# A change to a kernel

A Trainium2 kernel in raw Bass. Each change is traced through the code before it is run; then its result is given, and at the end why.

## The inputs

The reference program's inputs, by name, type and shape:

~~~text
x: float32 [32, 256, 256]
ctx_1024: float32 [32, 77, 256]
mask_BxS2_bf0: bool [32, 77]
L0_xattn_W: float32 [256, 256]
L0_xattn_b: float32 [256]
L0_ffn_W_r: float32 [256, 256]
L0_ffn_W_k: float32 [256, 256]
L0_ffn_W_v: float32 [256, 256]
L0_ffn_mu_r: float32 [256]
L0_ffn_mu_k: float32 [256]
~~~

## The kernel

This version passes the check below. Parts that the changes do not touch are left out, as marked.

~~~python
import concourse.bass as bass
from concourse import mybir
from contextlib import ExitStack
def xattn_rwkv_ffn_kernel(nc, x, ctx, mask, W, b, W_r, W_k, W_v, mu_r, mu_k, out):
    f32, f32r, u8 = mybir.dt.float32, mybir.dt.float32r, mybir.dt.uint8
    ALU, ACT, AX = mybir.AluOpType, mybir.ActivationFunctionType, mybir.AxisListType
    B, L, D = x.shape
    K = ctx.shape[1]
    P = 128
    PAIRS = B // 2
    T = 2 * L // P
    TB = L // P
    N = 2 * L
    C = D // P
# ... lines 15 to 18 left out
    out_rows = out.rearrange("b (t p) d -> p (b t) d", p=P)
    ctx_rows = ctx.rearrange("b k d -> k b d")
    es = ExitStack()
    with es:
        def sb(name, shape, dt=f32):
            return es.enter_context(nc.sbuf_tensor(name, shape, dt))
        def sem(name):
            return es.enter_context(nc.semaphore(name))
# ... lines 27 to 42 left out
        mv = sb("mv", [P, 2 * T, 2])
        ve = sb("ve", [P, 2 * T])
        rstd = sb("rstd", [P, 2 * T])
# ... lines 46 to 55 left out
        psums = sb("psums", [P, T])
        rinv = sb("rinv", [P, T])
        probT = sb("probT", [K, N])
        x1_both = sb("x1", [P, 2, T, D])
        x1 = [x1_both[:, i, :, :] for i in range(2)]
        w_rows = x1_both[:, :, :, :].rearrange("p i (m c) d -> p (i m) c d", c=C)
        bn2 = sb("bn2", [P, T, 6])
        xn2 = sb("xn2", [P, T, D])
        z = sb("z", [P, C, 2, L + 1])
        mur_z = sb("mur_z", [P, C, N])
        muk_z = sb("muk_z", [P, C, N])
        mixr = sb("mixr", [P, C, N])
        mixr_hi = sb("mixr_hi", [P, C, N], f32r)
        mixr_lo = sb("mixr_lo", [P, C, N], f32r)
        mixk = sb("mixk", [P, C, N])
        mixk_hi = sb("mixk_hi", [P, C, N], f32r)
        mixk_lo = sb("mixk_lo", [P, C, N], f32r)
        kact = sb("kact", [P, C, N])
        kact_hi = sb("kact_hi", [P, C, N], f32r)
        kact_lo = sb("kact_lo", [P, C, N], f32r)
        th = sb("th", [P, T, D])
# ... lines 77 to 91 stand in the diff
        y_loaded = [sem("y_loaded0"), sem("y_loaded1")]
        stored = sem("stored")
        ident_ready, pool_const = sem("ident_ready"), sem("pool_const")
        wT_done, wT_hi_ready, wT_lo_ready = sem("wT_done"), sem("wT_hi_ready"), sem("wT_lo_ready")
        dve_const, table_loaded = sem("dve_const"), sem("table_loaded")
        xnT_done, yT_done = sem("xnT_done"), sem("yT_done")
        xp_done, yp_done = sem("xp_done"), sem("yp_done")
        score_done, probT_done, attn_done = sem("score_done"), sem("probT_done"), sem("attn_done")
        zT_done, k_done, r_done, kv_done = sem("zT_done"), sem("k_done"), sem("r_done"), sem("kv_done")
        xnT_hi_ready, yT_ready = sem("xnT_hi_ready"), sem("yT_ready")
        xp_ready, yp_ready = sem("xp_ready"), sem("yp_ready")
        krelu_ready, kact_ready, kact_hi_ready = sem("krelu_ready"), sem("kact_ready"), sem("kact_hi_ready")
        z_ready, muk_z_ready, mur_z_ready = sem("z_ready"), sem("muk_z_ready"), sem("mur_z_ready")
        mixr_hi_ready = sem("mixr_hi_ready")
        prob_ready, th_ready, probT_ready = sem("prob_ready"), sem("th_ready"), sem("probT_ready")
        x1_ready, bn2_ready, mv2_ready = sem("x1_ready"), sem("bn2_ready"), sem("mv2_ready")
        bn1_ready, mv1_ready, xn_ready = sem("bn1_ready"), sem("mv1_ready"), sem("xn_ready")
        sc_ready, nmx_ready, rinv_ready = sem("sc_ready"), sem("nmx_ready"), sem("rinv_ready")
        mixr_ready, mixr_lo_ready = sem("mixr_ready"), sem("mixr_lo_ready")
        mixk_ready, mixk_hi_ready = sem("mixk_ready"), sem("mixk_hi_ready")
        g_ready = sem("g_ready")
        xnT_lo_ready = sem("xnT_lo_ready")
# ... lines 114 to 120 stand in the diff
            return isinstance(p, int) and p == n
        def loop(eng, step):
            for u in range(2, LOOP[0]):
                step(u, u % 2)
            with eng.Fori(LOOP[0] // 2, LOOP[1] // 2) as i:
                for s in range(2):
# ... lines 127 to 132 stand in the diff
            def load_x(p, par):
                if some(p - 2):
                    sp.wait_ge(x_loaded[par], 8 * (p - par))
                sp.dma_start(X[:, bass.ds(T * p, T), :], x_rows[:, bass.ds(T * p, T), :]).then_inc(x_loaded[par], 16)
            def load_y(p, par):
                if some(p - 2):
                    sp.wait_ge(attn_done, 2 * (p - 2) + 2)
                sp.dma_start(y[par][:, :, :], ctx_rows[:, bass.ds(2 * p, 2), :]).then_inc(y_loaded[par], 16)
            def store(p):
                sp.wait_ge(res_ready, 2 * p + 2)
                sp.dma_start(out_rows[:, bass.ds(T * p, T), :], g[:, :, :]).then_inc(stored, 16)
            load_x(0, 0)
            load_x(1, 1)
            load_y(0, 0)
            with nc.allow_non_contiguous_dma(reason="three vectors of one value a partition"):
                sp.dma_start(bias_col[:, :], b.rearrange("(c p) -> p c", p=P)).then_inc(small_loaded, 16)
                for i, m in enumerate((mu_r, mu_k)):
                    sp.dma_start(mu[:, i, :], m.rearrange("(c p) -> p c", p=P)).then_inc(small_loaded, 16)
            load_x(2, 0)
            load_y(1, 1)
            load_x(3, 1)
            load_y(2, 0)
            def step(u, s):
                if not (at(u, PAIRS - 2)):
                    load_x(u + 2, s)
# ... lines 158 to 166 stand in the diff
            pool.memset(neg_half[:, :], -0.5).then_inc(pool_const, 1)
            pool.wait_ge(ident_ready, 1)
            pool.affine_select(out=ident[:, :], in_=ident[:, :], compare_op=ALU.not_equal, fill=1.0,
                               base=0, pattern=[[-1, P]], channel_multiplier=1).then_inc(ident_ready, 1)
            pool.memset(z[:, :, :, 0:1], 0.0).then_inc(pool_const, 1)
            pool.wait_ge(pool_const, 2)
            def mixr_low(p):
                pool.wait_ge(mixr_hi_ready, p + 1)
                if some(p - 1):
                    pool.wait_ge(r_done, 2 * p)
# ... lines 177 to 187 stand in the diff
                if first is not None:
                    pool.wait_ge(mv1_ready, first + 1)
                    if some(first - 1):
                        pool.wait_ge(xn_ready, first)
                if second is not None:
                    pool.wait_ge(mv2_ready, second + 1)
                pool.nop(nofuse=True)
                pool.tensor_scalar(ve[:, a:z_], mv[:, a:z_, 1], EPS, None, ALU.add).then_inc(ve_ready, 1)
                if second is not None:
                    pool.tensor_scalar(nm2[:, :], mv[:, 0:T, 0], -1.0, None, ALU.mult).then_inc(nm2_ready, 1)
                pool.wait_ge(ve_ready, n)
                pool.tensor_tensor(rstd[:, a:z_], ve[:, a:z_], neg_half[:, a:z_], ALU.pow).then_inc(done, 1)
            def norm2(p, x1, alone=None):
                pool.wait_ge(nm2_ready, p + 1)
                if alone:
                    pool.wait_ge(rstd2_ready, alone)
                else:
                    pool.wait_ge(rstd_ready, p + 3)
                if some(p - 1):
                    pool.wait_ge(zT_done, C * p)
                pool.nop(nofuse=True)
                for t in range(T):
                    i = pool.tensor_scalar(xn2[:, t, :], x1[:, t, :], nm2[:, t:t + 1],
                                           rstd[:, t:t + 1], ALU.add, ALU.mult)
                i.then_inc(xn2_ready, 1)
            inv_std(None, 0, 1)
            inv_std(None, 1, 2)
# ... lines 215 to 221 stand in the diff
                norm2(u - 1, x1[1 - s])
                mixk_low(u - 1)
            loop(pool, step)
            mixr_low(PAIRS - 3)
# ... lines 226 to 232 stand in the diff
        def _(act):
            for m, w in enumerate((W, W_r, W_k, W_v)):
                act.dma_start(w_rows[:, m, :, :], w.rearrange("(c p) d -> p c d", p=P)).then_inc(w_loaded[m], 16)
            act.dma_start(mask_u8[:, :], mask.rearrange("b k -> (b k)").partition_broadcast(P)).then_inc(small_loaded, 16)
            act.wait_ge(pool_const, 1)
            act.activation(sc[:, 0, 0:2 * T], neg_half[:, :], ACT.Copy).then_inc(table_loaded, 1)
            def weight_high(m):
                act.wait_ge(wT_done, m + 1)
                if m == XP:
                    act.activation(wT_xp[:, :, :], w_banks[XP], ACT.Copy).then_inc(wT_hi_ready, 1)
                act.activation(wT_hi[:, m, :, :], w_banks[m], ACT.Copy,
                               scale=0.5 if m == WV else 1.0).then_inc(wT_hi_ready, 1)
            def xn_high(p):
                if some(p - 1):
                    act.wait_ge(xp_done, C * p)
                for c in range(C):
                    act.wait_ge(xnT_done, C * p + c + 1)
                    act.activation(xnT_hi[:, c, :], fixed[:, c, :], ACT.Copy).then_inc(xnT_hi_ready, 1)
            def copy_yT(p):
                if some(p - 1):
                    act.wait_ge(yp_done, p)
                act.wait_ge(yT_done, p + 1)
                act.activation(yT[:, :, :], score_bank[:, 0:C * KP].rearrange("p (c k) -> p c k", c=C),
                               ACT.Copy).then_inc(yT_ready, 1)
            def relu_xp_yp(p, par):
                if some(p - 1):
                    act.wait_ge(score_done, p)
                for c in range(C):
                    act.wait_ge(xp_done, C * p + c + 1)
                    act.activation(xp[:, c, :], swap[par][:, c, :], ACT.Relu,
                                   bias=bias_col[:, c:c + 1]).then_inc(xp_ready, 1)
                act.wait_ge(yp_done, p + 1)
                for c in range(C):
                    act.activation(yp[:, c, :], key_bank[:, c * KP:(c + 1) * KP], ACT.Relu,
                                   bias=bias_col[:, c:c + 1]).then_inc(yp_ready, 1)
            def exponentials(p):
                act.wait_ge(nmx_ready, p + 1)
                if some(p - 1):
                    act.wait_ge(probT_done, p)
                for t in range(T):
                    i = act.activation(prob[:, t, :], sc[:, t, :], ACT.Exp, bias=nmx[:, t:t + 1],
                                       accum_out=psums[:, t:t + 1])
                i.then_inc(prob_ready, 1)
            def copy_probT(p):
                act.wait_ge(probT_done, p + 1)
                if some(p - 1):
                    act.wait_ge(attn_done, 2 * p)
# ... lines 280 to 286 stand in the diff
                    act.activation(z[:, c, :, 1:L + 1], bank2[:, c, :].rearrange("p (b l) -> p b l", b=2),
                                   ACT.Copy).then_inc(z_ready, 1)
                    act.activation(muk_z[:, c, :], bank2[:, c, :], ACT.Copy,
                                   scale=mu[:, 1, c:c + 1]).then_inc(muk_z_ready, 1)
            def scale_mur_z(p):
                if some(p - 1):
                    act.wait_ge(mixr_ready, p)
                act.wait_ge(z_ready, C * p + C)
# ... lines 295 to 305 stand in the diff
                    act.wait_ge(r_done, 2 * p)
# ... lines 307 to 329 stand in the diff
            xn_high(0)
            copy_yT(0)
            weight_high(WK)
            weight_high(WV)
            act.wait_ge(small_loaded, 64)
            relu_xp_yp(0, 0)
            xn_high(1)
            exponentials(0)
            copy_probT(0)
            copy_yT(1)
# ... lines 340 to 347 stand in the diff
            def step(u, s):
                mixr_high(u - 2)
                relu_xp_yp(u, s)
# ... lines 351 to 357 stand in the diff
                copy_yT(u + 1)
                mixk_high(u - 1)
                scale_mur_z(u - 1)
            loop(act, step)
            mixr_high(PAIRS - 3)
            relu_xp_yp(PAIRS - 1, 1)
# ... lines 364 to 385 stand in the diff
                dve.wait_ge(wT_hi_ready, m + 2)
                dve.scalar_tensor_tensor(wT_lo[:, m, :, :], w_banks[m].rearrange("p (c d) -> p c d", c=C),
                                         0.5 if m == WV else 1.0, wT_hi[:, m, :, :].bitcast(f32),
                                         ALU.mult, ALU.subtract).then_inc(wT_lo_ready, 1)
            def stats1(p, par):
                dve.wait_ge(x_loaded[par], 8 * (p - par) + 16)
                if some(p - 1):
                    dve.wait_ge(mv1_ready, p)
                for t in range(T):
                    dve.bn_stats(bn1[:, t, :], X[:, T * p + t, :]).then_inc(bn1_ready, 1)
            def aggregate1(p):
                if some(p - 1):
                    dve.wait_ge(rstd_ready, p)
                    dve.wait_ge(xn_ready, p)
                dve.wait_ge(bn1_ready, T * p + T)
                dve.nop(nofuse=True)
                for t in range(T):
                    i = dve.bn_aggr(mv[:, T + t, :], bn1[:, t, :])
                i.then_inc(mv1_ready, 1)
            def norm1(p):
                dve.wait_ge(rstd_ready, p + 1)
                if some(p - 1):
                    dve.wait_ge(xnT_done, C * p)
                for t in range(T):
                    i = dve.tensor_scalar(xn[:, t, :], X[:, T * p + t, :], mv[:, T + t, 0:1], rstd[:, T + t:T + t + 1],
                                          ALU.subtract, ALU.mult)
                i.then_inc(xn_ready, 1)
            def xn_low(p):
                for c in range(C):
                    dve.wait_ge(xnT_hi_ready, C * p + c + 1)
                    dve.tensor_tensor(xnT_lo[:, c, :], fixed[:, c, :], xnT_hi[:, c, :].bitcast(f32),
                                      ALU.subtract).then_inc(xnT_lo_ready, 1)
            def mask_scores(p):
                dve.wait_ge(score_done, p + 1)
                dve.tensor_tensor(sc[:, :, :].rearrange("p (b t) k -> p b t k", b=2),
                                  score_bank[:, 0:T * K].rearrange("p (b t k) -> p b t k", b=2, k=K),
                                  mask_bias[:, bass.ds(2 * p, 2), :].unsqueeze(2).to_broadcast([P, 2, TB, K]),
                                  ALU.add).then_inc(sc_ready, 1)
                dve.wait_ge(sc_ready, p + 1)
                dve.tensor_reduce(nmx[:, :], sc[:, :, :], AX.X, ALU.max, negate=True).then_inc(nmx_ready, 1)
# ... lines 426 to 432 stand in the diff
                elif some(p - 2):
                    dve.wait_ge(res_ready, 2 * (p - 1))
# ... lines 435 to 441 stand in the diff
                    dve.wait_ge(x1_ready, T * p + t + 1)
                    dve.bn_stats(bn2[:, t, :], x1[:, t, :]).then_inc(bn2_ready, 1)
                if before:
                    dve.wait_ge(rstd2_ready, before)
                elif some(p - 1):
                    dve.wait_ge(rstd_ready, p + 2)
                dve.wait_ge(bn2_ready, T * p + T)
                dve.nop(nofuse=True)
                for t in range(T):
                    i = dve.bn_aggr(mv[:, t, :], bn2[:, t, :])
                i.then_inc(mv2_ready, 1)
            def mix(o, half, mu_z):
                return lambda c: dve.scalar_tensor_tensor(
                    o[:, c, :].rearrange("p (b l) -> p b l", b=2), z[:, c, :, 0:L], one_minus_mu[:, half, c:c + 1],
# ... lines 456 to 466 stand in the diff
                dve.wait_ge(mur_z_ready, C * p + C)
# ... lines 468 to 498 stand in the diff
            stats1(1, 1)
            aggregate1(1)
            weight_low(XP)
            xn_low(0)
            weight_low(WR)
            weight_low(WK)
            weight_low(WV)
            norm1(1)
            stats1(2, 0)
            aggregate1(2)
            dve.wait_ge(small_loaded, 64)
            dve.tensor_scalar(one_minus_mu[:, :, :], mu[:, :, :], -1.0, 1.0, ALU.mult, ALU.add).then_inc(dve_const, 1)
            dve.tensor_scalar(mask_bias[:, :, :], mask_u8[:, :].rearrange("p (b k) -> p b k", k=K), -3e38, 3e38,
                              ALU.mult, ALU.mult).then_inc(dve_const, 1)
            dve.wait_ge(dve_const, 2)
            dve.wait_ge(pool_const, 2)
            dve.wait_ge(table_loaded, 1)
            xn_low(1)
# ... lines 517 to 533 stand in the diff
                mask_scores(u)
                kact_low(u - 2)
                norm1(u + 1)
                if not at(u, PAIRS - 2):
                    aggregate1(u + 2)
# ... lines 539 to 569 stand in the diff
            def three(o, st_hi, st_lo, mv_hi, mv_lo):
                for c in range(C):
                    pe.matmul(o, st_hi(c), mv_hi(c), start=(c == 0), stop=False)
                    pe.matmul(o, st_hi(c), mv_lo(c), start=False, stop=False)
                    i = pe.matmul(o, st_lo(c), mv_hi(c), start=False, stop=(c == C - 1))
                return i
            def transpose_weight(m):
                pe.wait_ge(w_loaded[m], 16)
                for ci in range(C):
                    for co in range(C):
                        i = pe.transpose(w_banks[m][:, ci * D + co * P:ci * D + (co + 1) * P],
                                         w_rows[:, m, co, ci * P:(ci + 1) * P], ident[:, :])
                i.then_inc(wT_done, 1)
            def transpose_xn(p):
                pe.wait_ge(xn_ready, p + 1)
                if some(p - 3):
                    pe.wait_ge(th_ready, 2 * (p - 3) + 2)
                elif some(p - 1):
                    pe.wait_ge(xnT_lo_ready, C * p)
                for c in range(C):
                    for t in range(T):
                        i = pe.transpose(fixed[:, c, t * P:(t + 1) * P], xn[:, t, c * P:(c + 1) * P], ident[:, :])
                    i.then_inc(xnT_done, 1)
            def transpose_y(p, par):
                pe.wait_ge(y_loaded[par], 8 * (p - par) + 16)
                if some(p - 1):
                    pe.wait_ge(sc_ready, p)
                for c in range(C):
                    for bk in range(2):
                        i = pe.transpose(score_bank[:, c * KP + bk * K:c * KP + (bk + 1) * K],
                                         y[par][:, bk, c * P:(c + 1) * P], ident[0:K, 0:K])
                i.then_inc(yT_done, 1)
            def project_x(p, par):
                if some(p - 3):
                    pe.wait_ge(g_ready, 2 * (p - 3) + 2)
                elif some(p - 2):
                    pe.wait_ge(x1_ready, T * (p - 1))
                elif some(p - 1):
# ... lines 608 to 611 left out
                for e in range(C):
                    three(swap[par][:, e, :], lambda c: wT_hi[:, XP, c, e * P:(e + 1) * P],
                          lambda c: wT_lo[:, XP, c, e * P:(e + 1) * P],
                          lambda c: xnT_hi[:, c, :], lambda c: xnT_lo[:, c, :]).then_inc(xp_done, 1)
            def project_y(p):
                if at(p, 0):
                    pe.wait_ge(wT_lo_ready, 4)
                pe.wait_ge(yT_ready, p + 1)
                for e in range(C):
                    for c in range(C):
                        i = pe.matmul(key_bank[:, e * KP:(e + 1) * KP], wT_xp[:, c, e * P:(e + 1) * P],
                                      yT[:, c, :], start=(c == 0), stop=(c == C - 1))
                i.then_inc(yp_done, 1)
            def scores(p):
                pe.wait_ge(xp_ready, C * p + C)
                pe.wait_ge(yp_ready, C * p + C)
                for t in range(T):
                    bk = t // TB
                    for c in range(C):
                        i = pe.matmul(score_bank[:, t * K:(t + 1) * K], xp[:, c, t * P:(t + 1) * P],
                                      yp[:, c, bk * K:(bk + 1) * K], start=(c == 0), stop=(c == C - 1))
                i.then_inc(score_done, 1)
            def transpose_prob(p):
                pe.wait_ge(prob_ready, p + 1)
# ... lines 636 to 647 stand in the diff
            def transpose_xn2(p, bank2):
                pe.wait_ge(xn2_ready, p + 1)
                for c in range(C):
                    for t in range(T):
# ... lines 652 to 677 stand in the diff
            transpose_weight(XP)
            transpose_weight(WR)
            transpose_xn(0)
            transpose_y(0, 0)
            transpose_weight(WK)
            transpose_weight(WV)
            project_x(0, 0)
            project_y(0)
            transpose_xn(1)
            scores(0)
# ... lines 688 to 744 stand in the diff
    import numpy as _np
    import concourse.bacc as _bacc
    from concourse import mybir as _mybir
    from concourse.bass_utils import run_bass_kernel_spmd as _run
    nc = _bacc.Bacc("TRN2", target_bir_lowering=False, num_devices=1)
    arrays, args = {}, []
    for name in _INS:
        a = _np.ascontiguousarray(inputs[name])
        arrays[f"in_{name}_dram"] = a
        args.append(nc.dram_tensor(f"in_{name}_dram", a.shape, _mybir.dt.from_np(a.dtype), kind="ExternalInput").ap())
    shape = tuple(inputs["x"].shape)
    args.append(nc.dram_tensor("out_0_dram", shape, _mybir.dt.float32, kind="ExternalOutput").ap())
    xattn_rwkv_ffn_kernel(nc, *args)
    r = _run(nc, [arrays], core_ids=[0])
    return r.results[0]["out_0_dram"]
~~~

## The check

Each version is built for the chip and then run in the instruction-level simulator with its race detector on. The run must end, and the outputs must be finite and agree with the reference within bounds. A version can fail by a data race, a semaphore race, a deadlock, NaN or inf, wrong values, a read of memory that it has not written, or a refusal by the build. The simulator fills memory that was never written with NaN and refuses most reads of bytes that still belong to an earlier tile.

## Change 1, to the kernel above

~~~diff
--- before.py
+++ after.py
@@ -77,15 +77,14 @@
         g = sb("g", [P, T, D])
         swap = [es.enter_context(nc.psum_tensor(f"swap{i}", [P, 2, 512], f32)) for i in range(2)]
         fixed = es.enter_context(nc.psum_tensor("fixed", [P, 2, 512], f32))
-        key_bank = es.enter_context(nc.psum_tensor("key_bank", [P, 512], f32))
-        score_bank = es.enter_context(nc.psum_tensor("score_bank", [P, 512], f32))
+        singles = es.enter_context(nc.psum_tensor("singles", [P, 2, 512], f32))
+        key_bank, score_bank = singles[:, 0, :], singles[:, 1, :]
         def rows(bank2):
             return bank2[:, :, :].rearrange("p c (t d) -> p (c t) d", d=D)
-        w_banks = [swap[0][:, 0, :], swap[1][:, 0, :], swap[1][:, 1, :], key_bank[:, :]]
+        w_banks = [swap[0][:, 0, :], swap[1][:, 0, :], swap[1][:, 1, :], key_bank]
         x1_last = xn
         def banks(bank2):
             return [bank2[:, 0, :], bank2[:, 1, :]]
-        single_banks = [key_bank[:, :], score_bank[:, :]]
         w_loaded = [sem(f"w_loaded{m}") for m in range(4)]
         small_loaded = sem("small_loaded")
         x_loaded = [sem("x_loaded0"), sem("x_loaded1")]
@@ -114,7 +113,8 @@
         ve_ready, rstd_ready = sem("ve_ready"), sem("rstd_ready")
         rstd2_ready = sem("rstd2_ready")
         nm2_ready, xn2_ready = sem("nm2_ready"), sem("xn2_ready")
-        kact_lo_ready, mixk_lo_ready, res_ready = sem("kact_lo_ready"), sem("mixk_lo_ready"), sem("res_ready")
+        kact_lo_ready, mixk_lo_ready = sem("kact_lo_ready"), sem("mixk_lo_ready")
+        res_ready = sem("res_ready")
         def some(p):
             return not isinstance(p, int) or p >= 0
         def at(p, n):
@@ -127,6 +127,8 @@
                     step(2 * i + s, s)
             for u in range(LOOP[1], PAIRS - 1):
                 step(u, u % 2)
+        def count(tiles):
+            return tiles.stop - tiles.start
         block = es.enter_context(nc.Block())
         @block.sync
         def _(sp):
@@ -158,9 +160,13 @@
                 load_y(u + 1, 1 - s)
                 store(u - 2)
             loop(sp, step)
-            for p in (PAIRS - 3, PAIRS - 2, PAIRS - 1):
-                store(p)
-            sp.wait_ge(stored, 16 * PAIRS)
+            store(PAIRS - 3)
+            store(PAIRS - 2)
+            for h in range(2):
+                sp.wait_ge(res_ready, 2 * (PAIRS - 1) + h + 1)
+                sp.dma_start(out_rows[:, T * (PAIRS - 1) + 2 * h:T * (PAIRS - 1) + 2 * h + 2, :],
+                             g[:, 2 * h:2 * h + 2, :]).then_inc(stored, 16)
+            sp.wait_ge(stored, 16 * (PAIRS + 1))
         @block.gpsimd
         def _(pool):
             pool.memset(ident[:, :], 0.0).then_inc(ident_ready, 1)
@@ -177,11 +183,11 @@
                 pool.tensor_tensor(mixr_lo[:, :, :], mixr[:, :, :], mixr_hi[:, :, :].bitcast(f32),
                                    ALU.subtract).then_inc(mixr_lo_ready, 1)
             def mixk_low(p):
-                pool.wait_ge(mixk_hi_ready, p + 1)
+                pool.wait_ge(mixk_hi_ready, C * p + C)
                 if some(p - 1):
                     pool.wait_ge(k_done, C * p)
                 pool.tensor_tensor(mixk_lo[:, :, :], mixk[:, :, :], mixk_hi[:, :, :].bitcast(f32),
-                                   ALU.subtract).then_inc(mixk_lo_ready, 1)
+                                   ALU.subtract).then_inc(mixk_lo_ready, C)
             def inv_std(second, first, n):
                 a, z_ = (T if second is None else 0), (T if first is None else 2 * T)
                 done = rstd2_ready if first is None else rstd_ready
@@ -215,7 +221,6 @@
             inv_std(None, 2, 3)
             inv_std(0, None, 4)
             norm2(0, x1[0], alone=1)
-            mixk_low(0)
             def step(u, s):
                 mixr_low(u - 2)
                 inv_std(u - 1, u + 1, u + 3)
@@ -226,7 +231,6 @@
             inv_std(PAIRS - 2, None, PAIRS + 2)
             norm2(PAIRS - 2, x1[0], alone=2)
             inv_std(PAIRS - 1, None, PAIRS + 3)
-            norm2(PAIRS - 1, x1_last, alone=3)
             mixr_low(PAIRS - 2)
             mixr_low(PAIRS - 1)
         @block.scalar
@@ -280,7 +284,7 @@
                 act.activation(probT[:, :], key_bank[0:K, 0:N], ACT.Copy).then_inc(probT_ready, 1)
             def copy_z(p, bank2):
                 if some(p - 1):
-                    act.wait_ge(mixk_ready, p)
+                    act.wait_ge(mixk_ready, C * p)
                     act.wait_ge(mixr_ready, p)
                 for c in range(C):
                     act.wait_ge(zT_done, C * p + c + 1)
@@ -295,11 +299,11 @@
                 for c in range(C):
                     act.activation(mur_z[:, c, :].rearrange("p (b l) -> p b l", b=2), z[:, c, :, 1:L + 1],
                                    ACT.Copy, scale=mu[:, 0, c:c + 1]).then_inc(mur_z_ready, 1)
-            def mixk_high(p):
-                act.wait_ge(mixk_ready, p + 1)
+            def mixk_high(p, c=slice(0, C), n=C):
+                act.wait_ge(mixk_ready, C * p + n)
                 if some(p - 1):
                     act.wait_ge(k_done, C * p)
-                act.activation(mixk_hi[:, :, :], mixk[:, :, :], ACT.Copy).then_inc(mixk_hi_ready, 1)
+                act.activation(mixk_hi[:, c, :], mixk[:, c, :], ACT.Copy).then_inc(mixk_hi_ready, count(c))
             def mixr_high(p):
                 act.wait_ge(mixr_ready, p + 1)
                 if some(p - 1):
@@ -307,23 +311,23 @@
                 act.activation(mixr_hi[:, :, :], mixr[:, :, :], ACT.Copy).then_inc(mixr_hi_ready, 1)
             def relu_k(p, banks):
                 if some(p - 1):
-                    act.wait_ge(kact_lo_ready, p)
+                    act.wait_ge(kact_lo_ready, C * p)
                 for c in range(C):
                     act.wait_ge(k_done, C * p + c + 1)
                     act.activation(kact[:, c, :], banks[c], ACT.Relu).then_inc(krelu_ready, 1)
-            def square_k(p):
-                act.wait_ge(krelu_ready, C * p + C)
-                act.activation(kact[:, :, :], kact[:, :, :], ACT.Square).then_inc(kact_ready, 1)
-                act.wait_ge(kact_ready, p + 1)
+            def square_k(p, c=slice(0, C), n=C):
+                act.wait_ge(krelu_ready, C * p + n)
+                act.activation(kact[:, c, :], kact[:, c, :], ACT.Square).then_inc(kact_ready, count(c))
+                act.wait_ge(kact_ready, C * p + n)
                 if some(p - 1):
                     act.wait_ge(kv_done, 2 * p)
-                act.activation(kact_hi[:, :, :], kact[:, :, :], ACT.Copy).then_inc(kact_hi_ready, 1)
-            def tanh_r(p):
+                act.activation(kact_hi[:, c, :], kact[:, c, :], ACT.Copy).then_inc(kact_hi_ready, count(c))
+            def tanh_r(p, bank2):
                 if some(p - 1):
                     act.wait_ge(g_ready, 2 * p)
                 for h in range(2):
                     act.wait_ge(r_done, 2 * p + h + 1)
-                    act.activation(th[:, 2 * h:2 * h + 2, :], rows(fixed)[:, 2 * h:2 * h + 2, :], ACT.Tanh,
+                    act.activation(th[:, 2 * h:2 * h + 2, :], rows(bank2)[:, 2 * h:2 * h + 2, :], ACT.Tanh,
                                    scale=0.5).then_inc(th_ready, 1)
             weight_high(XP)
             weight_high(WR)
@@ -340,8 +344,8 @@
             relu_xp_yp(1, 1)
             xn_high(2)
             exponentials(1)
-            copy_z(0, swap[1])
             copy_probT(1)
+            copy_z(0, fixed)
             copy_yT(2)
             mixk_high(0)
             scale_mur_z(0)
@@ -351,7 +355,7 @@
                 relu_k(u - 2, banks(swap[1 - s]))
                 square_k(u - 2)
                 exponentials(u)
-                tanh_r(u - 2)
+                tanh_r(u - 2, fixed)
                 copy_z(u - 1, swap[s])
                 copy_probT(u)
                 xn_high(u + 1)
@@ -364,22 +368,24 @@
             relu_k(PAIRS - 3, banks(swap[0]))
             square_k(PAIRS - 3)
             exponentials(PAIRS - 1)
-            tanh_r(PAIRS - 3)
+            tanh_r(PAIRS - 3, fixed)
             copy_probT(PAIRS - 1)
-            copy_z(PAIRS - 2, fixed)
+            copy_z(PAIRS - 2, swap[1])
+            scale_mur_z(PAIRS - 2)
             mixk_high(PAIRS - 2)
-            scale_mur_z(PAIRS - 2)
+            copy_z(PAIRS - 1, singles)
+            for c in range(C):
+                mixk_high(PAIRS - 1, slice(c, c + 1), c + 1)
             mixr_high(PAIRS - 2)
-            relu_k(PAIRS - 2, single_banks)
-            copy_z(PAIRS - 1, swap[0])
+            relu_k(PAIRS - 2, banks(fixed))
             square_k(PAIRS - 2)
-            mixk_high(PAIRS - 1)
-            tanh_r(PAIRS - 2)
             scale_mur_z(PAIRS - 1)
             relu_k(PAIRS - 1, banks(swap[0]))
-            square_k(PAIRS - 1)
+            for c in range(C):
+                square_k(PAIRS - 1, slice(c, c + 1), c + 1)
+            tanh_r(PAIRS - 2, swap[1])
             mixr_high(PAIRS - 1)
-            tanh_r(PAIRS - 1)
+            tanh_r(PAIRS - 1, singles)
         @block.vector
         def _(dve):
             def weight_low(m):
@@ -426,7 +432,7 @@
             def reciprocal_sums(p):
                 dve.wait_ge(prob_ready, p + 1)
                 dve.reciprocal(rinv[:, :], psums[:, :]).then_inc(rinv_ready, 1)
-            def residual1(p, par, x1):
+            def residual1(p, bank2, x1):
                 dve.wait_ge(rinv_ready, p + 1)
                 if at(p, PAIRS - 1):
                     dve.wait_ge(xnT_done, C * PAIRS)
@@ -435,7 +441,7 @@
                 for t in range(T):
                     if t % TB == 0:
                         dve.wait_ge(attn_done, 2 * p + t // TB + 1)
-                    dve.scalar_tensor_tensor(x1[:, t, :], rows(swap[par])[:, t, :], rinv[:, t:t + 1],
+                    dve.scalar_tensor_tensor(x1[:, t, :], rows(bank2)[:, t, :], rinv[:, t:t + 1],
                                              X[:, T * p + t, :], ALU.mult, ALU.add).then_inc(x1_ready, 1)
             def stats2(p, x1, before=None):
                 for t in range(T):
@@ -456,11 +462,10 @@
                     mu_z[:, c, :].rearrange("p (b l) -> p b l", b=2), ALU.mult, ALU.add)
             def mix_k(p):
                 if some(p - 1):
-                    dve.wait_ge(mixk_lo_ready, p)
+                    dve.wait_ge(mixk_lo_ready, C * p)
                 for c in range(C):
                     dve.wait_ge(muk_z_ready, C * p + c + 1)
-                    i = mix(mixk, 1, muk_z)(c)
-                i.then_inc(mixk_ready, 1)
+                    mix(mixk, 1, muk_z)(c).then_inc(mixk_ready, 1)
             def mix_r(p):
                 if some(p - 1):
                     dve.wait_ge(mixr_lo_ready, p)
@@ -468,31 +473,36 @@
                 for c in range(C):
                     i = mix(mixr, 0, mur_z)(c)
                 i.then_inc(mixr_ready, 1)
-            def mixk_low(p):
-                dve.wait_ge(mixk_hi_ready, p + 1)
-                dve.wait_ge(k_done, C * p)
-                dve.tensor_tensor(mixk_lo[:, :, :], mixk[:, :, :], mixk_hi[:, :, :].bitcast(f32),
-                                  ALU.subtract).then_inc(mixk_lo_ready, 1)
-            def kact_low(p):
-                dve.wait_ge(kact_hi_ready, p + 1)
+            def mixk_low(p, c=slice(0, C), n=C):
+                dve.wait_ge(mixk_hi_ready, C * p + n)
+                if some(p - 1):
+                    dve.wait_ge(k_done, C * p)
+                dve.tensor_tensor(mixk_lo[:, c, :], mixk[:, c, :], mixk_hi[:, c, :].bitcast(f32),
+                                  ALU.subtract).then_inc(mixk_lo_ready, count(c))
+            def kact_low(p, c=slice(0, C), n=C):
+                dve.wait_ge(kact_hi_ready, C * p + n)
                 if some(p - 1):
                     dve.wait_ge(kv_done, 2 * p)
-                dve.tensor_tensor(kact_lo[:, :, :], kact[:, :, :], kact_hi[:, :, :].bitcast(f32),
-                                  ALU.subtract).then_inc(kact_lo_ready, 1)
-            def gate(p, par):
-                if some(p - 1):
+                dve.tensor_tensor(kact_lo[:, c, :], kact[:, c, :], kact_hi[:, c, :].bitcast(f32),
+                                  ALU.subtract).then_inc(kact_lo_ready, count(c))
+            def norm2(p, x1, alone):
+                dve.wait_ge(rstd2_ready, alone)
+                dve.wait_ge(zT_done, C * p)
+                for t in range(T):
+                    i = dve.tensor_scalar(xn2[:, t, :], x1[:, t, :], mv[:, t, 0:1], rstd[:, t:t + 1],
+                                          ALU.subtract, ALU.mult)
+                i.then_inc(xn2_ready, 1)
+            def gate(p, bank2, h):
+                if h == 0 and some(p - 1):
                     dve.wait_ge(stored, 16 * p)
-                for h in range(2):
-                    dve.wait_ge(th_ready, 2 * p + h + 1)
-                    dve.wait_ge(kv_done, 2 * p + h + 1)
-                    dve.scalar_tensor_tensor(g[:, 2 * h:2 * h + 2, :], th[:, 2 * h:2 * h + 2, :], 1.0,
-                                             rows(swap[1 - par])[:, 2 * h:2 * h + 2, :], ALU.add,
-                                             ALU.mult).then_inc(g_ready, 1)
-            def residual2(p, x1):
-                for h in range(2):
-                    dve.wait_ge(g_ready, 2 * p + h + 1)
-                    dve.tensor_tensor(g[:, 2 * h:2 * h + 2, :], g[:, 2 * h:2 * h + 2, :],
-                                      x1[:, 2 * h:2 * h + 2, :], ALU.add).then_inc(res_ready, 1)
+                dve.wait_ge(th_ready, 2 * p + h + 1)
+                dve.wait_ge(kv_done, 2 * p + h + 1)
+                dve.scalar_tensor_tensor(g[:, 2 * h:2 * h + 2, :], th[:, 2 * h:2 * h + 2, :], 1.0,
+                                         rows(bank2)[:, 2 * h:2 * h + 2, :], ALU.add, ALU.mult).then_inc(g_ready, 1)
+            def residual2(p, x1, h):
+                dve.wait_ge(g_ready, 2 * p + h + 1)
+                dve.tensor_tensor(g[:, 2 * h:2 * h + 2, :], g[:, 2 * h:2 * h + 2, :],
+                                  x1[:, 2 * h:2 * h + 2, :], ALU.add).then_inc(res_ready, 1)
             stats1(0, 0)
             aggregate1(0)
             norm1(0)
@@ -517,17 +527,18 @@
             mask_scores(0)
             norm1(2)
             reciprocal_sums(0)
-            residual1(0, 0, x1[0])
+            residual1(0, swap[0], x1[0])
             stats2(0, x1[0])
+            xn_low(2)
+            mask_scores(1)
             stats1(3, 1)
             aggregate1(3)
-            xn_low(2)
-            mask_scores(1)
             reciprocal_sums(1)
             mix_k(0)
+            mixk_low(0)
             mix_r(0)
             def step(u, s):
-                residual1(u - 1, 1 - s, x1[1 - s])
+                residual1(u - 1, swap[1 - s], x1[1 - s])
                 stats2(u - 1, x1[1 - s], before=1 if at(u, 2) else None)
                 if not at(u, PAIRS - 2):
                     stats1(u + 2, s)
@@ -539,31 +550,40 @@
                 reciprocal_sums(u)
                 mix_k(u - 1)
                 xn_low(u + 1)
-                gate(u - 2, s)
-                residual2(u - 2, x1[s])
+                gate(u - 2, swap[1 - s], 0)
+                gate(u - 2, swap[1 - s], 1)
+                residual2(u - 2, x1[s], 0)
+                residual2(u - 2, x1[s], 1)
                 mix_r(u - 1)
             loop(dve, step)
-            residual1(PAIRS - 2, 0, x1[0])
+            residual1(PAIRS - 2, swap[0], x1[0])
             stats2(PAIRS - 2, x1[0])
             mask_scores(PAIRS - 1)
             kact_low(PAIRS - 3)
             reciprocal_sums(PAIRS - 1)
-            residual1(PAIRS - 1, 1, x1_last)
+            residual1(PAIRS - 1, singles, x1_last)
             stats2(PAIRS - 1, x1_last, before=2)
             mix_k(PAIRS - 2)
-            gate(PAIRS - 3, 1)
+            mix_r(PAIRS - 2)
+            norm2(PAIRS - 1, x1_last, alone=3)
             mixk_low(PAIRS - 2)
-            residual2(PAIRS - 3, x1[1])
-            mix_r(PAIRS - 2)
+            for h in range(2):
+                gate(PAIRS - 3, swap[0], h)
             mix_k(PAIRS - 1)
-            mixk_low(PAIRS - 1)
+            for c in range(C):
+                mixk_low(PAIRS - 1, slice(c, c + 1), c + 1)
+            for h in range(2):
+                residual2(PAIRS - 3, x1[1], h)
             kact_low(PAIRS - 2)
             mix_r(PAIRS - 1)
-            gate(PAIRS - 2, 0)
-            residual2(PAIRS - 2, x1[0])
-            kact_low(PAIRS - 1)
-            gate(PAIRS - 1, 1)
-            residual2(PAIRS - 1, x1_last)
+            for c in range(C):
+                kact_low(PAIRS - 1, slice(c, c + 1), c + 1)
+            for h in range(2):
+                gate(PAIRS - 2, fixed, h)
+                residual2(PAIRS - 2, x1[0], h)
+            for h in range(2):
+                gate(PAIRS - 1, swap[0], h)
+                residual2(PAIRS - 1, x1_last, h)
         @block.tensor
         def _(pe):
             pe.wait_ge(ident_ready, 2)
@@ -636,12 +656,10 @@
                 for t in range(T):
                     i = pe.transpose(key_bank[0:K, t * P:(t + 1) * P], prob[:, t, :], ident[:, :])
                 i.then_inc(probT_done, 1)
-            def attend(p, par):
+            def attend(p, par, bank2):
                 pe.wait_ge(probT_ready, p + 1)
-                if some(p - 1) and not at(p, PAIRS - 1):
-                    pe.wait_ge(muk_z_ready, C * p)
-                for t in range(T):
-                    i = pe.matmul(rows(swap[par])[:, t, :], probT[:, t * P:(t + 1) * P],
+                for t in range(T):
+                    i = pe.matmul(rows(bank2)[:, t, :], probT[:, t * P:(t + 1) * P],
                                   y[par][:, t // TB, :], start=True, stop=True)
                     if t % TB == TB - 1:
                         i.then_inc(attn_done, 1)
@@ -652,26 +670,26 @@
                         i = pe.transpose(bank2[:, c, t * P:(t + 1) * P], xn2[:, t, c * P:(c + 1) * P], ident[:, :])
                     i.then_inc(zT_done, 1)
             def channel_k(p, banks, free=None):
-                pe.wait_ge(mixk_lo_ready, p + 1)
+                pe.wait_ge(mixk_lo_ready, C * p + C)
                 for e in range(C):
                     if free:
                         pe.wait_ge(*free(e))
                     three(banks[e], lambda c: wT_hi[:, WK, c, e * P:(e + 1) * P],
                           lambda c: wT_lo[:, WK, c, e * P:(e + 1) * P],
                           lambda c: mixk_hi[:, c, :], lambda c: mixk_lo[:, c, :]).then_inc(k_done, 1)
-            def channel_r(p, h):
+            def channel_r(p, bank2, h):
                 if h == 0:
                     pe.wait_ge(mixr_lo_ready, p + 1)
                 for t in (2 * h, 2 * h + 1):
-                    i = three(rows(fixed)[:, t, :], lambda c: mixr_hi[:, c, t * P:(t + 1) * P],
+                    i = three(rows(bank2)[:, t, :], lambda c: mixr_hi[:, c, t * P:(t + 1) * P],
                               lambda c: mixr_lo[:, c, t * P:(t + 1) * P],
                               lambda c: wT_hi[:, WR, c, :], lambda c: wT_lo[:, WR, c, :])
                 i.then_inc(r_done, 1)
-            def channel_kv(p, par, h):
+            def channel_kv(p, bank2, h):
                 if h == 0:
-                    pe.wait_ge(kact_lo_ready, p + 1)
+                    pe.wait_ge(kact_lo_ready, C * p + C)
                 for t in (2 * h, 2 * h + 1):
-                    i = three(rows(swap[1 - par])[:, t, :], lambda c: kact_hi[:, c, t * P:(t + 1) * P],
+                    i = three(rows(bank2)[:, t, :], lambda c: kact_hi[:, c, t * P:(t + 1) * P],
                               lambda c: kact_lo[:, c, t * P:(t + 1) * P],
                               lambda c: wT_hi[:, WV, c, :], lambda c: wT_lo[:, WV, c, :])
                 i.then_inc(kv_done, 1)
@@ -688,57 +706,58 @@
             project_x(1, 1)
             transpose_prob(0)
             transpose_y(1, 1)
-            attend(0, 0)
+            attend(0, 0, swap[0])
             project_y(1)
             transpose_xn(2)
             scores(1)
             project_x(2, 0)
-            transpose_xn2(0, swap[1])
             transpose_prob(1)
             transpose_y(2, 0)
-            attend(1, 1)
+            transpose_xn2(0, fixed)
+            attend(1, 1, swap[1])
             def step(u, s):
                 if not at(u, 2):
                     project_x(u, s)
                 project_y(u)
                 channel_k(u - 2, banks(swap[1 - s]), lambda e: (x1_ready, T * (u - 1) + TB * (e + 1)))
                 scores(u)
-                channel_r(u - 2, 0)
-                channel_r(u - 2, 1)
+                channel_r(u - 2, fixed, 0)
+                channel_r(u - 2, fixed, 1)
                 transpose_xn2(u - 1, swap[s])
                 transpose_prob(u)
-                channel_kv(u - 2, s, 0)
+                channel_kv(u - 2, swap[1 - s], 0)
                 transpose_xn(u + 1)
                 transpose_y(u + 1, 1 - s)
-                channel_kv(u - 2, s, 1)
-                attend(u, s)
+                channel_kv(u - 2, swap[1 - s], 1)
+                pe.wait_ge(muk_z_ready, C * u)
+                attend(u, s, swap[s])
             loop(pe, step)
             p = PAIRS - 1
             project_x(p, 1)
             project_y(p)
             channel_k(p - 2, banks(swap[0]), lambda e: (x1_ready, T * (p - 1) + TB * (e + 1)))
             scores(p)
-            channel_r(p - 2, 0)
-            channel_r(p - 2, 1)
+            channel_r(p - 2, fixed, 0)
+            channel_r(p - 2, fixed, 1)
             transpose_prob(p)
-            pe.wait_ge(th_ready, 2 * (p - 2) + 2)
-            transpose_xn2(p - 1, fixed)
-            attend(p, 1)
-            channel_kv(p - 2, 1, 0)
-            channel_kv(p - 2, 1, 1)
-            channel_k(p - 1, single_banks, lambda e: ((probT_ready, PAIRS), (sc_ready, PAIRS))[e])
-            pe.wait_ge(g_ready, 2 * (p - 2) + 2)
-            transpose_xn2(p, swap[0])
-            channel_r(p - 1, 0)
-            channel_r(p - 1, 1)
-            channel_k(p, banks(swap[0]), lambda e: (muk_z_ready, C * PAIRS))
-            channel_kv(p - 1, 0, 0)
-            channel_kv(p - 1, 0, 1)
-            pe.wait_ge(th_ready, 2 * (p - 1) + 2)
-            channel_r(p, 0)
-            channel_r(p, 1)
-            channel_kv(p, 1, 0)
-            channel_kv(p, 1, 1)
+            transpose_xn2(p - 1, swap[1])
+            attend(p, 1, singles)
+            channel_kv(p - 2, swap[0], 0)
+            channel_kv(p - 2, swap[0], 1)
+            pe.wait_ge(x1_ready, T * PAIRS)
+            transpose_xn2(p, singles)
+            channel_k(p - 1, banks(fixed), lambda e: (th_ready, 2 * (p - 2) + 2))
+            channel_k(p, banks(swap[0]), lambda e: (g_ready, 2 * (p - 2) + 2))
+            pe.wait_ge(muk_z_ready, C * p)
+            channel_r(p - 1, swap[1], 0)
+            channel_r(p - 1, swap[1], 1)
+            channel_kv(p - 1, fixed, 0)
+            channel_kv(p - 1, fixed, 1)
+            pe.wait_ge(muk_z_ready, C * PAIRS)
+            channel_r(p, singles, 0)
+            channel_r(p, singles, 1)
+            channel_kv(p, swap[0], 0)
+            channel_kv(p, swap[0], 1)
 _INS = ['x', 'ctx_1024', 'mask_BxS2_bf0', 'L0_xattn_W', 'L0_xattn_b', 'L0_ffn_W_r', 'L0_ffn_W_k', 'L0_ffn_W_v',
         'L0_ffn_mu_r', 'L0_ffn_mu_k']
 def kernel(**inputs):
~~~

### Trace

1. Hunks in order.
- PSUM: `key_bank`/`score_bank` become views of `singles` [P,2,512]. `single_banks` is dropped.
- `count(tiles)` is added. SP's last store splits into two halves, final wait `16 * (PAIRS + 1)`.
- `mixk_*` and `kact_*` semaphores now count C per pair. `mixk_low(0)` moves from Pool to DVE, and so does `norm2(PAIRS-1)`.
- `copy_z(0)` and `transpose_xn2(0)` move from `swap[1]` to `fixed`, after `copy_probT(1)` on ACT.
- `gate`, `residual1`, `attend`, `channel_r`, `channel_kv` and `tanh_r` take a bank. The `attend` wait on `muk_z_ready` moves to the loop step.
- The tails of ACT, DVE and PE are reordered over `fixed`, `swap[0]`, `swap[1]` and `singles`.

2. Space and views. PSUM was 2+2+2+1+1 = 8 banks and is now 2+2+2+2 = 8. `key_bank[0:K, 0:N]` and `score_bank[:, 0:C*KP].rearrange` slice a [P,512] view, each inside one 2 KiB bank. `rows(singles)` gives four rows, two per bank. With C = 2, D = 256, T = 4, TB = 2, one `three` group never crosses a bank.

3. Counts, C = 2. `mix_k` increments once per c, two per pair. Readers: `copy_z` waits `C * p`, `mixk_high` waits `C*p + n`. `mixk_hi_ready` rises by `count(c)`, either 2 at once or 1+1, and is read at `C*p + C` by Pool and `C*p + n` by DVE. `mixk_lo_ready` rises by C from Pool and by `count(c)` from DVE; `mix_k` waits `C * p`, `channel_k` waits `C*p + C`. For `kact`: `square_k` waits `C*p + n` on `krelu_ready` and `kact_ready`, `relu_k` waits `C * p`, `channel_kv` waits `C*p + C`. Every printed wait was converted. The project_x lines left out cannot be checked.

4. Is an increment of 2 on a compute instruction legal? The Trainium skill's overview says compute semaphores step by 1, DMA ones by 16. No printed line before used 2 on compute. That statement contrasts unit steps with DMA's 16, and an increment carries a value; some risk of a refusal remains.

5. Two engines increment `mixk_lo_ready`: DVE for p=0, Pool for 1..PAIRS-3, DVE for the last two. Pool's p=1 needs `mixk_hi_ready >= 4`, hence `mixk_ready >= 4`, hence `mix_k(1)`, which waited for `mixk_lo_ready >= 2`. At PAIRS-2, `mix_k(PAIRS-2)` waited for Pool's last. The handovers are ordered. The bytes are too: Pool's p=1 write waits `k_done >= 2`.

6. Prologue, `fixed`. `transpose_xn2(0, fixed)` waits only `xn2_ready >= 1`, and stats2(0), its source, precedes `xn_low(2)` on DVE. Could it overwrite xnT of pair 2? PE first passes `transpose_y(2, 0)`, which waits `sc_ready >= 2`; `mask_scores(1)` is issued after `xn_low(2)`, whose own wait follows `xn_high(2)`, and DVE is strict FIFO. Next writer: `channel_r(0, fixed)` waits `mixr_lo_ready >= 1`, behind `mix_r(0)`, behind `mix_k(0)`, which took `muk_z_ready >= 2`, after both reads by `copy_z(0)`. `transpose_xn(3)` waits `th_ready >= 2`.

7. `attend(1, 1, swap[1])` lost its muk_z wait. `swap[1]` now holds only pair 1's projection, read by `relu_xp_yp(1)`; `probT_ready >= 2` comes later on ACT. In the loop, `pe.wait_ge(muk_z_ready, C * u)` covers `copy_z(u-1, swap[s])`: at u=2 that is 4, at PAIRS-2 it is C*(PAIRS-2). Exact.

8. Prologue deadlock. DVE `mixk_low(0)` needs ACT `mixk_high(0)`, behind `copy_yT(2)`, behind `copy_z(0)`. PE supplies these after `transpose_prob(1)` and `transpose_y(2)`, needing exponentials(1) and `sc_ready >= 2`, both from DVE work already issued. Pool's `norm2(0)` needs `mv2_ready >= 1`, also earlier. No cycle. Moving `xn_low(2)` and `mask_scores(1)` before `stats1(3)` asks nothing of pair 3.

9. Tail, write Q=PAIRS. `transpose_xn2(Q-2, swap[1])`: PE took `xp_ready` C*Q in scores(Q-1), so the ReLU reads are over. `attend(Q-1, singles)`: `probT_ready >= Q` implies key bank copied, and through prob, nmx and sc the score bank read. Bank 0 is read by `residual1` while PE writes bank 1, disjoint banks. Then `x1_ready >= T*Q` guards `transpose_xn2(Q-1, singles)`, and `muk_z_ready >= C*Q` guards `channel_r(Q-1, singles)`.

10. Other tail banks. `channel_k(Q-2, fixed)` waits th for Q-3, the last reader of `fixed`. `channel_kv(Q-2, fixed)` waits `kact_lo_ready >= C*(Q-1)`, behind relu_k. `channel_k(Q-1, swap[0])` waits `g_ready >= 2*(Q-3)+2`, and `channel_kv(Q-1, swap[0])` waits `kact_lo_ready >= C*Q`. `channel_r(Q-2, swap[1])` waits `muk_z_ready >= C*(Q-1)`. Readers name the same banks: relu_k fixed/swap0, tanh_r swap1/singles, gate fixed/swap0.

11. DVE `norm2(Q-1)`. `rstd2_ready` reaches 3 at Pool's third stand-alone inv_std, which waited `mv2_ready`; this also orders DVE's own `mv` write before the scalar reads, where the skill's Vector page warns that DRAIN is no fence. `zT_done >= C*(Q-1)` frees xn2 and orders Pool's earlier `xn2_ready` increment. Two fp32 [P,1] scalars match norm1's form; (x-mean)*rstd equals the Pool formula.

12. Tail deadlock walk. ACT: scale_mur_z(Q-2) lets DVE finish mix_r(Q-2) and norm2(Q-1); mixk_high(Q-2) is issued before copy_z(Q-1), so DVE's mixk_low(Q-2) can pass. PE does transpose_xn2(Q-1), then channel_k(Q-2), raising `k_done` to C*(Q-1), which mixk_high(Q-1) needs; channel_k(Q-2) needs only mixk_low(Q-2) and tanh_r(Q-3). gate(Q-3) precedes mix_k(Q-1) and needs channel_kv(Q-3), fed by kact_low(Q-3). square_k(Q-1) waits `kv_done` 2*(Q-1): channel_kv(Q-2) needs kact_low(Q-2) and channel_r(Q-2), whose mixr_high(Q-2) is earlier on ACT. tanh_r(Q-2) needs gate(Q-3). mixr_high(Q-1) needs mix_r(Q-1), before kact_low(Q-1). tanh_r(Q-1) needs gate(Q-2). It all drains.

13. Overwrites in SBUF. copy_z(Q-1) waits `mixk_ready >= C*(Q-1)` and `mixr_ready >= Q-1`, freeing z and muk_z. relu_k(Q-1) waits kact_lo of Q-2. mix_k(Q-1) waits mixk_lo of Q-2. residual2(Q-3) runs late, but nothing rewrites `x1[1]`.

14. Stores. gate(Q-1, h=0) waits `stored >= 16*(Q-1)`, that is stores 0..Q-2 whole; no half store can add yet, since each follows that gate. The half-0 DMA reads `g[:, 0:2]` while DVE writes `g[:, 2:4]`, disjoint. Total 16*(Q-1)+32 = 16*(Q+1), the final wait.

15. Weighing: no race, cycle or miscount appears. The riskiest new access is `transpose_xn2(0, fixed)` over pair 2's xnT, closed by `pe.wait_ge(sc_ready, p)` in `transpose_y(2, 0)`. Remaining doubt: compute increments of 2 and the unseen project_x lines. A pass is forecast.

Verdict before the run: it passes the check (chance of passing: 87 in 100).

### Result

The version passed the check.

## Why change 1 passed

A near version deadlocked:

~~~text
DeadlockException: Deadlock detected!
simulate(): machine quiescent with 7 timeline(s) still parked — deadlock:
  Core 0: ACT waits for DVE, DVE waits for ACT.
  The program has branches, so an instruction said to be still to come may never run.
  Core 0: ACT is stuck at I-862 (EventSemaphore, just before kernel.py:291): mixr_ready (Sem151) is 14 and must be >= 15. DVE I-1743 (TensorScalarPtr, kernel.py:460) would add 1, but comes 4 instructions after I-1737, where DVE is stuck; 1 more instruction would add to it.
[cut]
~~~

From that version to this one:

~~~diff
--- before.py
+++ after.py
@@ -565,4 +565,5 @@
             stats2(PAIRS - 1, x1_last, before=2)
             mix_k(PAIRS - 2)
+            mix_r(PAIRS - 2)
             norm2(PAIRS - 1, x1_last, alone=3)
             mixk_low(PAIRS - 2)
@@ -570,5 +571,4 @@
                 gate(PAIRS - 3, swap[0], h)
             mix_k(PAIRS - 1)
-            mix_r(PAIRS - 2)
             for c in range(C):
                 mixk_low(PAIRS - 1, slice(c, c + 1), c + 1)
~~~

In the tail, ACT's `copy_z(PAIRS - 1, singles)` begins with `act.wait_ge(mixr_ready, p)`, so it needs `mix_r(PAIRS - 2)` complete. DVE's `mix_k(PAIRS - 1)` waits for `muk_z_ready`, which only that `copy_z` raises. DVE issues its stream in order, so `mix_r(PAIRS - 2)` must stand before `mix_k(PAIRS - 1)`. Here it does, directly after `mix_k(PAIRS - 2)`. Its own input wait is met by `scale_mur_z(PAIRS - 2)`, which ACT issues before `copy_z(PAIRS - 1, singles)`.

The near version put `mix_r(PAIRS - 2)` after `mix_k(PAIRS - 1)`. Its message says ACT waits for `mixr_ready` >= 15 while it is 14, and that the DVE instruction that would add 1 comes 4 instructions after the one where DVE is stuck. With 15 read as `PAIRS - 1`, 14 is the count after pairs 0 to 13, and one further instruction, `mix_r(PAIRS - 1)`, could add. The DVE half of the message is cut; its stuck wait is likely the `muk_z_ready` one in `mix_k(PAIRS - 1)`. The rule, in-order streams with blocking waits forming a cycle, follows from the code and matches the message.

The trace in hindsight. Steps 12 and 13 together decided it: step 12 has `scale_mur_z(Q-2)` feed `mix_r(Q-2)`, and step 13 names `copy_z(Q-1)`'s wait `mixr_ready >= Q-1`. Step 12 did not set that wait against the order of `mix_r(Q-2)` and `mix_k(Q-1)`, the place that breaks in the near version; step 15 instead named a PSUM overwrite as riskiest.

Step 8 is false in "both from DVE work already issued": `exponentials(1)` is ACT work, `act.activation(prob[:, t, :], ...)`, fed by DVE's `nmx_ready`. Its conclusion of no cycle stands.

The pass settles for the checker step 4's doubt over compute increments of 2, and the left-out `project_x` lines of step 3; it settles nothing about the chip.

To carry over. When the tail of a multi-engine pipeline is reordered, list for each reuse wait such as `mixr_ready` the instruction that satisfies it, and check that it stands on its engine before any instruction that waits for the blocked engine's next output.
